# A change to a kernel

A Trainium2 kernel in raw Bass. Each change is traced through the code before it is run; then its result is given, and at the end why.

## The inputs

From the reference program:

~~~python
kernel_name = 'mk_gnn_resnorm_d2_gnn_r32_e8f6f0'
~~~

The reference program's inputs, by name, type and shape:

~~~text
x: float32 [512, 256]
src: int32 [16384]
dst: int32 [16384]
edge_attr_512: float32 [16384, 512]
L0_gnn_m0_w: float32 [512, 256]
L0_gnn_m0_b: float32 [256]
L0_gnn_m1_w: float32 [256, 256]
L0_gnn_m1_b: float32 [256]
L0_gnn_m2_w: float32 [256, 256]
L0_gnn_m2_b: float32 [256]
L0_gnn_d0_w: float32 [256, 1024]
L0_gnn_d0_b: float32 [1024]
L0_gnn_d1_w: float32 [1024, 1024]
L0_gnn_d1_b: float32 [1024]
L0_gnn_d2_w: float32 [1024, 256]
L0_gnn_d2_b: float32 [256]
L0_gnn_ln1_g: float32 [256]
L0_gnn_ln1_b: float32 [256]
L0_gnn_ln2_g: float32 [256]
L0_gnn_ln2_b: float32 [256]
L1_gnn_Wq: float32 [256, 256]
L1_gnn_Wk: float32 [256, 256]
L1_gnn_Wv: float32 [256, 256]
L1_gnn_O_w: float32 [256, 256]
L1_gnn_O_b: float32 [256]
L1_gnn_ln1_w: float32 [256]
L1_gnn_ln1_b: float32 [256]
L1_gnn_f1_w: float32 [256, 512]
L1_gnn_f1_b: float32 [512]
L1_gnn_f2_w: float32 [512, 256]
L1_gnn_f2_b: float32 [256]
L1_gnn_ln2_w: float32 [256]
L1_gnn_ln2_b: float32 [256]
L1_gnn_gru_w_ih: float32 [256, 768]
L1_gnn_gru_w_hh: float32 [256, 768]
L1_gnn_gru_b_ih: float32 [768]
L1_gnn_gru_b_hh: float32 [768]
~~~

## The kernel

This version passes the check below. Parts that the changes do not touch are left out, as marked.

~~~python
from contextlib import ExitStack
import concourse.bass as bass
from concourse import mybir
F32 = mybir.dt.float32
F32R = mybir.dt.float32r
BF16 = mybir.dt.bfloat16
FP16 = mybir.dt.float16
I32 = mybir.dt.int32
ALU = mybir.AluOpType
ACT = mybir.ActivationFunctionType
AX_X = mybir.AxisListType.X
P = 128
N = 512
H = 256
E = 16384
EIN = 512
D = 1024
HEADS = 8
DH = H // HEADS
BLK = 512
TB = BLK // P
NBLK = E // BLK
KE = EIN // P
KH = H // P
KD = D // P
NC = N // P
LN_EPS = 1e-5
WINDOW = 4
PACK_BITS = 12
RSQRT_SEED = 0x5F3759DF - (1 << 22)
COLS = {}
# ... lines 32 to 36 left out
NCOLS = _at
ROWS = {}
# ... lines 39 to 44 left out
NROWS = _at
def gnn_kernel(nc, x_rows_d, edges_d, src_d, dst_d, w0_d, w1_d, w2_d, m2b_d, cols_d, rows_d, d0_d, d1_d, d2_d,
               wqk_d, wv_d, wo_d, f1_d, f2_d, wih_d, whh_d, out_d):
    ctx = ExitStack()
    with ctx:
        mem = [ctx]
        def sb(name, shape, dt=F32):
            return mem[0].enter_context(nc.sbuf_tensor(name, shape, dt))
        def sem(name):
            return ctx.enter_context(nc.semaphore(name))
# ... lines 55 to 90 left out
        src_unit = sb("src_unit", [P, E // P])
        packed = w_raw[:, 0:2 * N].bitcast(I32).rearrange("p (r n) -> p r n", r=2)
        part = w_raw[:, 2 * N:4 * N].bitcast(I32).rearrange("p (r n) -> p r n", r=2)
        edge_mem.close()
        node_mem = ExitStack()
        mem[0] = node_mem
        rows = sb("rows", [P, NROWS])
        res = sb("res", [P, NC, H])
        hat = sb("hat", [P, NC, H])
        stats = sb("stats", [P, NC, 6])
        mean_var = sb("mean_var", [P, NC, 2])
        half_var = sb("half_var", [P, NC])
        rstd = sb("rstd", [P, NC])
        sq = sb("sq", [P, NC])
        h_rows = sb("h_rows", [P, NC, H])
        skip = sb("skip", [P, NC, H])
        skip2 = sb("skip2", [P, NC, H])
        xp = sb("xp", [P, NC, H])
        act_T = sb("act_T", [P, KH, N])
        bias_sum = sb("bias_sum", [P, 2, H])
        node_mlp_mem = ExitStack()
        mem[0] = node_mlp_mem
        d_T = sb("d_T", [P, 4, N])
        d0_hi = sb("d0_hi", [P, KD, N], F32R)
        d0_lo = sb("d0_lo", [P, KD, N], F32R)
        d1_hi = sb("d1_hi", [P, KD, N], F32R)
        d1_lo = sb("d1_lo", [P, KD, N], F32R)
        d1w_hi = sb("d1w_hi", [P, 2, KD, P], F32R)
        d1w_lo = sb("d1w_lo", [P, 2, KD, P], F32R)
        d2w_hi = sb("d2w_hi", [P, KD, H], F32R)
        d2w_lo = sb("d2w_lo", [P, KD, H], F32R)
        sum_T = d_T[:, 0:KH]
        d2_w = d0_w[:].rearrange("p k (j n) -> p (k j) n", n=H)
        node_mlp_mem.close()
        second_mem = ExitStack()
        mem[0] = second_mem
        prod2 = sb("prod2", [P, HEADS * HEADS * DH])
        wqk = sb("wqk", [P, KH, 2 * H])
        wv = sb("wv", [P, KH, H])
        wo = sb("wo", [P, KH, H])
        f1_w = sb("f1_w", [P, KH, 2 * H])
        f2_w = sb("f2_w", [P, 4, H])
        w_ih = sb("w_ih", [P, KH, 3 * H])
        w_hh = sb("w_hh", [P, KH, 3 * H])
        w_rz = sb("w_rz", [P, KH, 2 * H])
        qk_rows = sb("qk_rows", [P, NC, 2 * H])
        v_rows = sb("v_rows", [P, NC, H])
        prod01 = sb("prod01", [P, 2, HEADS * HEADS * DH])
        probs = sb("probs", [P, NC, HEADS, HEADS])
        top = sb("top", [P, NC * HEADS])
        total = sb("total", [P, NC * HEADS])
        x1 = sb("x1", [P, NC, H])
        b_gru = sb("b_gru", [P, 4 * H])
        b_gru_hi = sb("b_gru_hi", [P, 4 * H], F32R)
        b_gru_lo = sb("b_gru_lo", [P, 4 * H], F32R)
        ones = sb("ones", [P, P], F32R)
        cand = sb("cand", [P, NC, H])
        f1_T = sb("f1_T", [P, 4, N])
        prod = (prod01[:, 0], prod01[:, 1], prod2[:], f1_T[:].rearrange("p k n -> p (k n)"))
        rz = prod01[:, 0].rearrange("p (c n) -> p c n", c=NC)
        one_less_z = prod01[:, 1, 0:NC * H].rearrange("p (c f) -> p c f", c=NC)
        kept = prod01[:, 1, NC * H:].rearrange("p (c f) -> p c f", c=NC)
        second_mem.close()
        node_mem.close()
        mem[0] = ctx
        ps = ctx.enter_context(nc.psum_tensor("ps", [P, 8, 512], F32))
        SUM, CNT = 4, 6
        SCORE_BANK, OUT_BANK = (2, 6, 2), (0, 1, 3)
        GRU_BANKS = (0, 4, 6, 0)
        CHUNKS = (range(0, NC // 2), range(NC // 2, NC))
        NH = N // 2
        HALF = (slice(0, NH), slice(NH, N))
        def col(name, i):
            at, _ = COLS[name]
            return cols[:, at + i:at + i + 1]
        def span(name):
            at, size = ROWS[name]
            return at, at + size
        def row(name, lo=0, n=None):
            at, size = ROWS[name]
            return rows[:, at + lo:at + lo + (n or size)]
        def product_rows(c):
            return ps[:, 4 + c, 0:H]
        def sum_rows(c):
            return ps[:, (0, 1, CNT, CNT + 1)[c], 0:H]
        def turned_bank(half, k):
            return ps[:, 2 + half, k * NH:(k + 1) * NH]
        def row_half(r):
            return r.rearrange("p (a f) -> p a f", a=1).to_broadcast([P, NC // 2, H])
        def bias_row(i):
            return bias_sum[:, i]
        def row_all(name):
            return row(name).rearrange("p (a f) -> p a f", a=1).to_broadcast([P, NC, H])
        x_loaded = [sem("x_loaded0"), sem("x_loaded1")]
        x0_loaded = [sem("x0_loaded0"), sem("x0_loaded1")]
        w_loaded = [sem(f"w_loaded{g}") for g in range(4)]
        m2b_loaded, idx_loaded, x0_hi_done = sem("m2b_loaded"), sem("idx_loaded"), sem("x0_hi_done")
        cols_loaded, early_loaded, rows_loaded = sem("cols_loaded"), sem("early_loaded"), sem("rows_loaded")
        d2_loaded, second_loaded = sem("d2_loaded"), sem("second_loaded")
        iota_ready = sem("iota_ready")
        ident_zero, ident_ready = sem("ident_zero"), sem("ident_ready")
        w_hi_done, w_split = sem("w_hi_done"), sem("w_split")
        idx_step = sem("idx_step")
        x_hi_done, x_lo_done = sem("x_hi_done"), sem("x_lo_done")
        l0_done, l1_done, l2_done = sem("l0_done"), sem("l1_done"), sem("l2_done")
        gelu0, gelu1, gelu2 = sem("gelu0"), sem("gelu1"), sem("gelu2")
        lo0_done, lo1_done, lo2_done = sem("lo0_done"), sem("lo1_done"), sem("lo2_done")
        m2_biased = sem("m2_biased")
        hot_ready, tile_summed = sem("hot_ready"), sem("tile_summed")
        count_out, count_step = sem("count_out"), sem("count_step")
        sum_scaled, sum_turned = sem("sum_scaled"), sem("sum_turned")
        hat_ready, hat_turned, act_ready = sem("hat_ready"), sem("hat_turned"), sem("act_ready")
        skip_ready = sem("skip_ready")
        d0_done, d1_done, d2_done = sem("d0_done"), sem("d1_done"), sem("d2_done")
        gelu_out, gelu_split = sem("gelu_out"), sem("gelu_split")
        d1w_hi_done, d1w_split = sem("d1w_hi_done"), sem("d1w_split")
        d2w_hi_done, d2w_split = sem("d2w_hi_done"), sem("d2w_split")
        qkv_done, qkv_out = sem("qkv_done"), sem("qkv_out")
        scores_ready, exp_done = sem("scores_ready"), sem("exp_done")
        prod_ready, prod_summed = sem("prod_ready"), sem("prod_summed")
        x1_out, x1_ready, gathered = sem("x1_out"), sem("x1_ready"), sem("gathered")
        rz_weights = sem("rz_weights")
        bias_sums, b_hi_done, b_split = sem("bias_sums"), sem("b_hi_done"), sem("b_split")
        o_done, f1_done, f1_relu, f2_done = sem("o_done"), sem("f1_done"), sem("f1_relu"), sem("f2_done")
        gru_done, rz_sig = sem("gru_done"), sem("rz_sig")
        cand_ready, cand_tanh = sem("cand_ready"), sem("cand_tanh")
        out_ready, out_stored = sem("out_ready"), sem("out_stored")
        dve_step = sem("dve_step")
        W = [slice(g * KH * H, (g + 1) * KH * H) for g in range(4)]
        K_HALF = (slice(0, KE // 2), slice(KE // 2, KE))
        block = ctx.enter_context(nc.Block())
        def wait(eng, s, value):
            if not isinstance(value, int) or value > 0:
                eng.wait_ge(s, value)
        LEAD = 2
        ROUNDS = (NBLK - LEAD - 2) // WINDOW
        class Iteration:
            def __init__(self, b, rnd=None):
                self.b, self.rnd = b, rnd
                self.phase, self.par = b % WINDOW, b % 2
            def count(self, per_block, more=0):
                fixed = per_block * self.b + more
                return fixed if self.rnd is None else self.rnd * (WINDOW * per_block) + fixed
            def windows(self, per_window, more=0):
                fixed = per_window * (self.b // WINDOW) + more
                return fixed if self.rnd is None else self.rnd * per_window + fixed
            def first(self):
                return self.rnd is None and self.b == 0
            def has(self, back=0):
                return self.rnd is not None or 0 <= self.b - back < NBLK
        def iterations(eng, one):
            for b in range(LEAD):
                one(Iteration(b))
            with eng.Fori(0, ROUNDS) as rnd:
                for j in range(WINDOW):
                    one(Iteration(LEAD + j, rnd))
            for b in range(LEAD + ROUNDS * WINDOW, NBLK + 1):
                one(Iteration(b))
        def bank0(it):
            return 2 * it.par
        def bank1(it):
            return 2 - 2 * it.par
        @block.sync
        def _(sp):
            def load_x(b, par, split):
                wait(sp, x_lo_done, split)
                src = edges_d[b] if isinstance(b, int) else edges_d[bass.ds(b, 1)].rearrange("a p n -> p (a n)")
                sp.dma_start(x_raw[:, par].rearrange("p k e -> p (k e)"), src).then_inc(x_loaded[par], 16)
            for g, (ws, ks) in enumerate(zip(W[:2], K_HALF)):
                sp.dma_start(w_raw[:, ws], w0_d[:, ws]).then_inc(w_loaded[g], 16)
                sp.dma_start(x_raw[:, 0, ks].rearrange("p k e -> p (k e)"),
                             edges_d[0][:, ks.start * BLK:ks.stop * BLK]).then_inc(x0_loaded[g], 16)
            sp.dma_start(w_raw[:, W[2]], w1_d).then_inc(w_loaded[2], 16)
            sp.dma_start(w_raw[:, W[3]], w2_d).then_inc(w_loaded[3], 16)
            load_x(1, 1, 0)
            with sp.Fori(0, (NBLK - 2) // 2) as g:
                for par in range(2):
                    load_x(g * 2 + (2 + par), par, g * 4 + (2 + 2 * par))
            sp.dma_start(x_rows[:].rearrange("p c f -> p (c f)"), x_rows_d).then_inc(early_loaded, 16)
            sp.dma_start(d0_w[:].rearrange("p a b -> p (a b)"), d0_d).then_inc(early_loaded, 16)
            sp.dma_start(d1_w[:].rearrange("p a b -> p (a b)"), d1_d).then_inc(early_loaded, 16)
            sp.wait_ge(tile_summed, E // P)
            sp.wait_ge(count_step, 1 + 8 * (NBLK // WINDOW))
            sp.dma_start(rows[:], rows_d.to_broadcast([P, NROWS])).then_inc(rows_loaded, 16)
            sp.wait_ge(d0_done, 2 * KD)
            sp.dma_start(d2_w, d2_d.rearrange("p (a b) -> p a b", b=H)).then_inc(d2_loaded, 16)
            sp.wait_ge(d1_done, KD)
            for dst, src in ((wqk, wqk_d), (wv, wv_d), (w_ih, wih_d), (w_hh, whh_d), (wo, wo_d), (f1_w, f1_d), (f2_w, f2_d)):
                sp.dma_start(dst[:].rearrange("p a b -> p (a b)"), src).then_inc(second_loaded, 16)
            for c in range(NC):
                sp.wait_ge(out_ready, c + 1)
                sp.dma_start(out_d[c], hat[:, c]).then_inc(out_stored, 16)
            sp.wait_ge(out_stored, 16 * NC)
        SECOND = 16 * 7
        @block.gpsimd
        def _(pool):
# ... lines 287 to 293 left out
            for i, (norm_bias, bias) in enumerate((("ln1_b", "d2_b"), ("t_ln1_b", "f2_b"))):
                pool.tensor_tensor(bias_sum[:, i], row(norm_bias), row(bias), ALU.add).then_inc(bias_sums, 2)
            pool.wait_ge(second_loaded, SECOND)
            pool.tensor_tensor(w_rz[:], w_ih[:, :, 0:2 * H], w_hh[:, :, 0:2 * H], ALU.add).then_inc(rz_weights, 1)
            one = slice(0, 1)
# ... lines 299 to 303 left out
        def _(act):
            act.dma_start(src_i[:], src_d).then_inc(idx_loaded, 16)
            act.dma_start(dst_i[:], dst_d).then_inc(idx_loaded, 16)
            act.dma_start(cols[:], cols_d).then_inc(cols_loaded, 16)
            act.dma_start(m2b[:].rearrange("p a f -> p (a f)"), m2b_d.to_broadcast([P, 2 * H])).then_inc(m2b_loaded, 16)
            for g, ws in enumerate(W):
                act.wait_ge(w_loaded[g], 16)
                nc.scalar.activation(w_hi[:, ws], w_raw[:, ws], ACT.Copy).then_inc(w_hi_done, 1)
                if g < 2:
                    act.wait_ge(x0_loaded[g], 16)
                    nc.scalar.activation(x_hi[:, 0, K_HALF[g]], x_raw[:, 0, K_HALF[g]], ACT.Copy).then_inc(x0_hi_done, 1)
            act.wait_ge(cols_loaded, 16)
            def edge(it):
# ... lines 317 to 323 left out
                if it.has():
                    for done, lo_done, read, out, out_hi, bank, bias, signal in (
                            (l0_done, lo0_done, l1_done, m0, m0_hi, bank0(it), "m0_b", gelu0),
                            (l1_done, lo1_done, l2_done, m1, m1_hi, bank1(it), "m1_b", gelu1)):
                        for m in range(KH):
                            act.wait_ge(done, it.count(2, m + 1))
                            wait(act, lo_done, it.count(2, m - 1))
                            nc.scalar.activation(out[:, m], ps[:, bank + m], ACT.Gelu, bias=col(bias, m))
                            wait(act, read, it.count(2, 0))
                            nc.scalar.activation(out_hi[:, m], ps[:, bank + m], ACT.Gelu,
                                                 bias=col(bias, m)).then_inc(signal, 1)
                if it.phase == 0 and it.has(1):
                    act.wait_ge(tile_summed, it.count(4, 0))
                    act.wait_ge(count_step, it.windows(8, -7))
                    for r in range(2):
                        nc.scalar.activation(packed[:, r], ps[:, CNT + r], ACT.Copy).then_inc(count_out, 1)
            iterations(act, edge)
            turned = [0]
            def affine(half, scale, bias):
                turned[0] += 1
                act.wait_ge(hat_turned, turned[0])
                for k in range(KH):
                    out, src = act_T[:, k, HALF[half]], turned_bank(half, k)
                    if scale:
                        nc.scalar.activation(out, src, ACT.Identity, bias=col(bias, k),
                                             scale=col(scale, k)).then_inc(act_ready, 1)
                    else:
                        nc.scalar.activation(out, src, ACT.Copy).then_inc(act_ready, 1)
            def round_d1w(m):
                if m >= 2:
                    act.wait_ge(d1_done, m - 1)
                nc.scalar.activation(d1w_hi[:, m % 2], d1_w[:, :, m * P:(m + 1) * P], ACT.Copy).then_inc(d1w_hi_done, 1)
            def gelu_split_out(i, out, bias, hi):
                if i >= 4:
                    act.wait_ge(gelu_split, i - 3)
                nc.scalar.activation(d_T[:, i % 4, 0:hi.shape[-1]], out, ACT.Gelu, bias=bias)
                nc.scalar.activation(hi, out, ACT.Gelu, bias=bias).then_inc(gelu_out, 1)
            act.wait_ge(early_loaded, 48)
            round_d1w(0)
            round_d1w(1)
            affine(0, "ln1_g", "ln1_b")
            for i in range(2 * KD):
                half, m = divmod(i, KD)
                if i == 2:
                    affine(1, "ln1_g", "ln1_b")
                act.wait_ge(d0_done, i + 1)
                gelu_split_out(i, ps[:, 4 + m % 4, 0:NH], col("d0_b", m), d0_hi[:, m, HALF[half]])
            for m in range(KD):
                act.wait_ge(d1_done, m + 1)
                gelu_split_out(2 * KD + m, ps[:, m % 4], col("d1_b", m), d1_hi[:, m])
                if m + 2 < KD:
                    round_d1w(m + 2)
                if m in (3, 4):
                    act.wait_ge(d2_loaded, 16)
                    ks = slice((m - 3) * 4, (m - 3) * 4 + 4)
                    nc.scalar.activation(d2w_hi[:, ks], d2_w[:, ks], ACT.Copy).then_inc(d2w_hi_done, 1)
            def qkv(c):
                act.wait_ge(qkv_done, c + 1)
                nc.scalar.activation(qk_rows[:, c], ps[:, c % 2], ACT.Copy).then_inc(qkv_out, 1)
                nc.scalar.activation(v_rows[:, c], ps[:, 4 + c % 2, 0:H], ACT.Copy).then_inc(qkv_out, 1)
            def exponential(c, at):
                act.wait_ge(scores_ready, at)
                nc.scalar.activation(probs[:, c], probs[:, c], ACT.Exp, scale=float(DH) ** -0.5).then_inc(exp_done, 1)
            def sums_out(c, at):
                act.wait_ge(prod_summed, at)
                nc.scalar.activation(x1[:, c], ps[:, OUT_BANK[c], 0:H], ACT.Copy).then_inc(x1_out, 1)
            affine(0, None, None)
            qkv(0)
            qkv(1)
            affine(1, None, None)
            exponential(0, 1)
            exponential(1, 2)
            qkv(2)
            qkv(3)
            sums_out(0, 3)
            exponential(3, 3)
            exponential(2, 4)
            sums_out(1, 5)
            sums_out(2, 6)
            act.wait_ge(bias_sums, 7)
            nc.scalar.activation(b_gru_hi[0:1], b_gru[0:1], ACT.Copy).then_inc(b_hi_done, 1)
            for half in range(2):
                affine(half, None, None)
            for half in range(2):
                affine(half, "t_ln1_w", "t_ln1_b")
                for pair in range(2):
                    act.wait_ge(f1_done, 2 * half + pair + 1)
                    for m in (2 * pair, 2 * pair + 1):
                        nc.scalar.activation(f1_T[:, m, HALF[half]], ps[:, pair, (m % 2) * NH:(m % 2 + 1) * NH], ACT.Relu,
                                             bias=col("f1_b", m)).then_inc(f1_relu, 1)
            affine(0, "t_ln2_w", "t_ln2_b")
            for c in range(NC):
                if c == 1:
                    affine(1, "t_ln2_w", "t_ln2_b")
                act.wait_ge(gru_done, c + 1)
                nc.scalar.activation(rz[:, c], ps[:, GRU_BANKS[c]], ACT.Sigmoid)
                nc.scalar.activation(one_less_z[:, c], ps[:, GRU_BANKS[c], H:2 * H], ACT.Sigmoid,
                                     scale=-1.0).then_inc(rz_sig, 1)
                if c:
                    act.wait_ge(cand_ready, c)
                    nc.scalar.activation(cand[:, c - 1], cand[:, c - 1], ACT.Tanh).then_inc(cand_tanh, 1)
            act.wait_ge(cand_ready, NC)
            nc.scalar.activation(cand[:, NC - 1], cand[:, NC - 1], ACT.Tanh).then_inc(cand_tanh, 1)
        @block.vector
        def _(dve):
            def split_x(par, landed, freed):
                dve.wait_ge(x_loaded[par], landed)
                wait(dve, l0_done, freed)
                nc.vector.tensor_copy(x_hi[:, par], x_raw[:, par]).then_inc(x_hi_done, 1)
            def rest_x(par, half, rounded, at):
                dve.wait_ge(rounded, at)
                ks = slice(2 * half, 2 * half + 2)
                nc.vector.tensor_tensor(x_lo[:, par, ks], x_raw[:, par, ks], x_hi[:, par, ks].bitcast(F32),
                                        ALU.subtract).then_inc(x_lo_done, 1)
            def rest_w(g):
                dve.wait_ge(w_hi_done, g + 1)
                nc.vector.tensor_tensor(w_lo[:, W[g]], w_raw[:, W[g]], w_hi[:, W[g]].bitcast(F32),
                                        ALU.subtract).then_inc(w_split, 1)
            for g in range(2):
# ... lines 443 to 460 left out
            def hot(it, t):
                wait(dve, tile_summed, it.count(4, t - 7))
                at = bass.ds(it.count(4, t), 1)
                nc.vector.tensor_scalar(dst_hot[:, it.par, t], iota[:], dst_f[:, at], None, ALU.is_equal)
                nc.vector.tensor_scalar(pack_hot[:, it.par, t], iota[:, 0:2 * P], src_in[:, at], src_unit[:, at],
                                        ALU.is_equal, ALU.mult)
                nc.vector.tensor_scalar(src_hot[:, it.par, t], iota[:], src_f[:, at], None,
                                        ALU.is_equal).then_inc(hot_ready, 1)
            def rest(it, m, gelu, x, hi, lo, signal, back):
                dve.wait_ge(gelu, it.count(2, m + 1 - 2 * back))
                nc.vector.tensor_tensor(lo[:, m], x[:, m], hi[:, m].bitcast(F32), ALU.subtract).then_inc(signal, 1)
            def unpack(it, r):
                dve.wait_ge(count_out, it.windows(2, r - 1))
                dve.wait_ge(count_step, it.windows(8, 4 * r - 7))
                nc.vector.tensor_scalar(part[:, 0], packed[:, r], (1 << PACK_BITS) - 1, None,
                                        ALU.bitwise_and).then_inc(count_step, 1)
                nc.vector.tensor_scalar(part[:, 1], packed[:, r], PACK_BITS, None,
                                        ALU.logical_shift_right).then_inc(count_step, 1)
                for q in range(2):
                    dve.wait_ge(count_step, it.windows(8, 4 * r + q - 6))
                    s = 2 * q + r
                    nc.vector.tensor_tensor(count[:, s], count[:, s], part[:, q], ALU.add).then_inc(count_step, 1)
# ... lines 483 to 520 left out
            def step(ins):
                steps[0] += 1
                ins.then_inc(dve_step, 1)
                return steps[0]
            def link(ins):
                dve.wait_ge(dve_step, step(ins))
            def moments(chunks):
                cs = slice(chunks[0], chunks[-1] + 1)
                for c in chunks:
                    ins = nc.vector.bn_aggr(mean_var[:, c], stats[:, c])
                link(ins)
                link(nc.vector.tensor_scalar(half_var[:, cs], mean_var[:, cs, 1], LN_EPS, 0.5, ALU.add, ALU.mult))
                link(nc.vector.tensor_scalar(rstd[:, cs].bitcast(I32), half_var[:, cs].bitcast(I32), -0.5,
                                             float(RSQRT_SEED), ALU.mult, ALU.add))
                for _ in range(3):
                    for c in chunks:
                        one = slice(c, c + 1)
                        ins = nc.vector.scalar_tensor_tensor(sq[:, one], rstd[:, one], half_var[:, one], rstd[:, one],
                                                             ALU.mult, ALU.mult)
                    link(ins)
                    link(nc.vector.scalar_tensor_tensor(rstd[:, cs], sq[:, cs], 1.5, rstd[:, cs], ALU.subtract, ALU.mult,
                                                        reverse0=True))
            def normed(src, out, c):
                return nc.vector.tensor_scalar(out[:, c], src[:, c], mean_var[:, c, 0:1], rstd[:, c:c + 1],
                                               ALU.subtract, ALU.mult)
            def sums_and_stats(chunks, done, product, add):
                written = []
                for c in chunks:
                    dve.wait_ge(done, c + 1)
                    written.append(step(nc.vector.tensor_tensor(res[:, c], product(c), add[:, c], ALU.add)))
                for c, at in zip(chunks, written):
                    dve.wait_ge(dve_step, at)
                    ins = nc.vector.bn_stats(stats[:, c], res[:, c])
                link(ins)
            def norm(half, done, product, add):
                sums_and_stats(CHUNKS[half], done, product, add)
                moments(CHUNKS[half])
                hats_written(half, lambda c: normed(res, hat, c))
            hats = [0]
            def hats_written(half, one):
                for c in CHUNKS[half]:
                    one(c).then_inc(hat_ready, 1)
                hats[0] += len(CHUNKS[half])
            def rows_after(half, weight, bias, add, hat_count):
                dve.wait_ge(hat_ready, hat_count)
                cs = slice(2 * half, 2 * half + 2)
                out = skip if add else h_rows
                link(nc.vector.tensor_tensor(out[:, cs], hat[:, cs], row_half(row(weight)), ALU.mult))
                nc.vector.tensor_tensor(out[:, cs], out[:, cs], row_half(add if add else row(bias)), ALU.add).then_inc(skip_ready, 1)
                skips[0] += 1
            skips = [0]
            def rest_d1w(m):
                dve.wait_ge(d1w_hi_done, m + 1)
                nc.vector.tensor_tensor(d1w_lo[:, m % 2], d1_w[:, :, m * P:(m + 1) * P], d1w_hi[:, m % 2].bitcast(F32),
                                        ALU.subtract).then_inc(d1w_split, 1)
            def rest_gelu(i, n, hi, lo):
                dve.wait_ge(gelu_out, i + 1)
                nc.vector.tensor_tensor(lo, d_T[:, i % 4, 0:n], hi.bitcast(F32), ALU.subtract).then_inc(gelu_split, 1)
            dve.wait_ge(tile_summed, E // P)
            for m in range(KH):
                nc.vector.tensor_scalar(sum_T[:, m], ps[:, SUM + m], 1.0 / 30.0, None, ALU.mult).then_inc(sum_scaled, 1)
            dve.wait_ge(early_loaded, 48)
            for half in range(2):
                norm(half, sum_turned, sum_rows, x_rows)
            for i in range(2 * KD):
                half, m = divmod(i, KD)
                rest_gelu(i, NH, d0_hi[:, m, HALF[half]], d0_lo[:, m, HALF[half]])
                if i in (4, 10):
                    rest_d1w(i // 10)
            for r in range(2):
                unpack(Iteration(NBLK), r)
            for m in range(KD):
                rest_gelu(2 * KD + m, N, d1_hi[:, m], d1_lo[:, m])
                if m + 2 < KD:
                    rest_d1w(m + 2)
                if m == 2:
                    dve.wait_ge(rows_loaded, 16)
                    dve.wait_ge(bias_sums, 4)
                    for half in range(2):
                        rows_after(half, "ln1_g", None, bias_row(0), hats[0])
                    link(nc.vector.tensor_tensor(skip2[:], x_rows[:], row_all("ln2_b"), ALU.add))
                if m in (3, 4):
                    dve.wait_ge(d2w_hi_done, m - 2)
                    ks = slice((m - 3) * 4, (m - 3) * 4 + 4)
                    nc.vector.tensor_tensor(d2w_lo[:, ks], d2_w[:, ks], d2w_hi[:, ks].bitcast(F32),
                                            ALU.subtract).then_inc(d2w_split, 1)
            dve.wait_ge(skip_ready, skips[0])
            def between_norms(chunks):
                marks = [step(nc.vector.scalar_tensor_tensor(res[:, c], res[:, c], mean_var[:, c, 0:1], row("ln2_g"),
                                                             ALU.subtract, ALU.mult)) for c in chunks]
                for i, c in enumerate(chunks):
                    dve.wait_ge(dve_step, marks[i])
                    marks[i] = step(nc.vector.scalar_tensor_tensor(res[:, c], res[:, c], rstd[:, c:c + 1], skip2[:, c],
                                                                   ALU.mult, ALU.add))
                for i, c in enumerate(chunks):
                    dve.wait_ge(dve_step, marks[i])
                    ins = nc.vector.bn_stats(stats[:, c], res[:, c])
                link(ins)
            sums_and_stats(CHUNKS[0], d2_done, product_rows, skip)
            moments(CHUNKS[0])
            between_norms(CHUNKS[0])
            sums_and_stats(CHUNKS[1], d2_done, product_rows, skip)
            moments(range(NC))
            hats_written(0, lambda c: normed(res, xp, c))
            between_norms(CHUNKS[1])
            moments(CHUNKS[1])
            hats_written(1, lambda c: normed(res, xp, c))
            pairs = [P, HEADS, HEADS, DH]
            def score_products(c):
                dve.wait_ge(qkv_out, 2 * c + 2)
                q = qk_rows[:, c, 0:H].rearrange("p (h a d) -> p h a d", h=HEADS, a=1).to_broadcast(pairs)
                k = qk_rows[:, c, H:2 * H].rearrange("p (a g d) -> p a g d", a=1, g=HEADS).to_broadcast(pairs)
                view = prod[c].rearrange("p (d h g) -> p h g d", h=HEADS, g=HEADS)
                return nc.vector.tensor_tensor(view, q, k, ALU.mult)
            def scores(c, at):
                dve.wait_ge(prod_summed, at)
                part_sums = ps[:, SCORE_BANK[c], 0:H].rearrange("p (d r) -> p r d", d=4)
                link(nc.vector.tensor_reduce(probs[:, c].rearrange("p h g -> p (h g)"), part_sums, AX_X, ALU.add))
            def each_g(t, c):
                return t[:, c * HEADS:(c + 1) * HEADS].rearrange("p (r a) -> p r a", a=1).to_broadcast([P, HEADS, HEADS])
            def less_top(c):
                link(nc.vector.tensor_reduce(top[:, c * HEADS:(c + 1) * HEADS], probs[:, c], AX_X, ALU.max))
                nc.vector.tensor_tensor(probs[:, c], probs[:, c], each_g(top, c), ALU.subtract).then_inc(scores_ready, 1)
            def softmax(c, at):
                dve.wait_ge(exp_done, at)
                one = slice(c * HEADS, (c + 1) * HEADS)
                link(nc.vector.tensor_reduce(total[:, one], probs[:, c], AX_X, ALU.add))
                link(nc.vector.reciprocal(total[:, one], total[:, one]))
                link(nc.vector.tensor_tensor(probs[:, c], probs[:, c], each_g(total, c), ALU.mult))
            def out_products(c):
                sm = probs[:, c].rearrange("p h (g a) -> p g h a", a=1).to_broadcast(pairs)
                v = v_rows[:, c].rearrange("p (g a d) -> p g a d", a=1, g=HEADS).to_broadcast(pairs)
                nc.vector.tensor_tensor(prod[c].rearrange("p (g h d) -> p g h d", h=HEADS, g=HEADS), sm, v,
                                        ALU.mult).then_inc(prod_ready, 1)
            score_products(0).then_inc(prod_ready, 1)
            score_products(1).then_inc(prod_ready, 1)
            for c in range(2):
                scores(c, c + 1)
                less_top(c)
                softmax(c, c + 1)
                if c == 0:
                    out_products(c)
                    nc.vector.tensor_tensor(skip[:, 0:2], xp[:, 0:2], row_half(row("O_b")), ALU.add)
            score_products(2).then_inc(prod_ready, 1)
            out_products(1)
            link(score_products(3))
            link(nc.vector.tensor_reduce(probs[:, 3].rearrange("p h g -> p (h g)"),
                                         prod[3].rearrange("p (d r) -> p r d", d=DH), AX_X, ALU.add))
            less_top(3)
            softmax(3, 3)
            scores(2, 4)
            less_top(2)
            softmax(2, 4)
            out_products(2)
            dve.wait_ge(hat_ready, hats[0])
            nc.vector.tensor_tensor(skip[:, 2:4], xp[:, 2:4], row_half(row("O_b")), ALU.add)
            sm = probs[:, 3].rearrange("p h (a g) -> p h a g", a=1).to_broadcast([P, HEADS, DH, HEADS])
            v = v_rows[:, 3].rearrange("p (a g d) -> p a d g", a=1, g=HEADS).to_broadcast([P, HEADS, DH, HEADS])
            view = prod[3].rearrange("p (h d g) -> p h d g", h=HEADS, d=DH)
            link(nc.vector.tensor_tensor(view, sm, v, ALU.mult))
            nc.vector.tensor_reduce(x1[:, 3].rearrange("p (h d) -> p h d", h=HEADS), view, AX_X,
                                    ALU.add).then_inc(x1_ready, 1)
            dve.wait_ge(x1_ready, 1)
            dve.wait_ge(x1_out, NC - 1)
            dve.wait_ge(b_hi_done, 1)
            nc.vector.tensor_scalar(ones[0:1], ident[0:1], 0.0, 1.0, ALU.mult, ALU.add)
            nc.vector.tensor_tensor(b_gru_lo[0:1], b_gru[0:1], b_gru_hi[0:1].bitcast(F32), ALU.subtract).then_inc(b_split, 1)
            for half in range(2):
                dve.wait_ge(gathered, half + 1)
                hats_written(half, lambda c: nc.vector.tensor_tensor(hat[:, c], x1[:, c], product_rows(c), ALU.mult))
            for half in range(2):
# ... lines 692 to 698 left out
            def candidate_in(c):
                dve.wait_ge(rz_sig, c + 1)
                bank = GRU_BANKS[c] + 1
                at = step(nc.vector.tensor_tensor(cand[:, c], ps[:, bank, H:2 * H], rz[:, c, 0:H], ALU.mult))
                kept_at = step(nc.vector.tensor_tensor(kept[:, c], h_rows[:, c], rz[:, c, H:2 * H], ALU.mult))
                dve.wait_ge(dve_step, at)
                nc.vector.tensor_tensor(cand[:, c], cand[:, c], ps[:, bank, 0:H], ALU.add).then_inc(cand_ready, 1)
                dve.wait_ge(dve_step, kept_at)
                link(nc.vector.tensor_tensor(kept[:, c], kept[:, c], xp[:, c], ALU.add))
            def gru_out(c):
                dve.wait_ge(cand_tanh, c + 1)
                link(nc.vector.tensor_tensor(res[:, c], one_less_z[:, c], cand[:, c], ALU.mult))
                link(nc.vector.tensor_tensor(res[:, c], res[:, c], kept[:, c], ALU.add))
                step(nc.vector.bn_stats(stats[:, c], res[:, c]))
            def last_norm(half):
                dve.wait_ge(dve_step, steps[0])
                moments(CHUNKS[half])
                for c in CHUNKS[half]:
                    normed(res, hat, c).then_inc(out_ready, 1)
# ... lines 718 to 726 left out
        def _(pe):
            def w(n, k, m, part):
                at = ((0, KE, KE + KH)[n] + k) * H
                return part[:, at + m * P:at + (m + 1) * P]
            def passes(a_hi, a_lo, b_hi, b_lo):
                return (a_hi, b_hi), (a_hi, b_lo), (a_lo, b_hi)
            def layer(it, n, bank, hi, lo, chunks, free, free_count, in_ready, in_count, done):
                for m in range(KH):
                    wait(pe, free, it.count(*free_count(m)))
                    for k in range(chunks):
                        if m == 0:
                            for s, value in in_ready(k):
                                pe.wait_ge(s, value)
                        ops = passes(w(n, k, m, w_hi), w(n, k, m, w_lo), hi[:, k], lo[:, k])
                        for i, (a, b) in enumerate(ops):
                            last = nc.tensor.matmul(ps[:, bank + m], a, b, start=(k == 0 and i == 0),
                                                    stop=(k == chunks - 1 and i == 2))
                    last.then_inc(done, 1)
# ... lines 745 to 781 left out
            def edge(it):
# ... lines 783 to 797 left out
                if it.has():
                    messages(it)
            def keep_warm(products, bank):
                for _ in range(products):
                    nc.tensor.matmul(ps[:, bank, 0:P], ident[:], ident[:], start=True, stop=True)
            pe.wait_ge(ident_ready, 1)
            keep_warm(16, 0)
# ... lines 805 to 816 left out
            def turn_rows(src, half):
                for i, c in enumerate(CHUNKS[half]):
                    hats[0] += 1
                    pe.wait_ge(hat_ready, hats[0])
                    for k in range(KH):
                        last = nc.tensor.transpose(turned_bank(half, k)[:, i * P:(i + 1) * P], src[:, c, k * P:(k + 1) * P],
                                                   ident[:])
                last.then_inc(hat_turned, 1)
                acts[0] += KH
                return acts[0]
            def to_columns(weights, chunks, m, rhs, half, out):
                for k in range(chunks):
                    last = nc.tensor.matmul(out, weights[:, k, m * P:(m + 1) * P], rhs[:, k, HALF[half]], start=(k == 0),
                                            stop=(k == chunks - 1))
                return last
            def to_rows(lhs, chunks, weights, half, done):
                for c in CHUNKS[half]:
                    for k in range(chunks):
                        last = nc.tensor.matmul(product_rows(c), lhs[:, k, c * P:(c + 1) * P], weights[:, k],
                                                start=(k == 0), stop=(k == chunks - 1))
                    last.then_inc(done, 1)
            pe.wait_ge(early_loaded, 48)
            turned = [turn_rows(hat, 0), None]
            for i in range(2 * KD):
                half, m = divmod(i, KD)
                if i == 2:
                    turned[1] = turn_rows(hat, 1)
                if m == 0:
                    pe.wait_ge(act_ready, turned[half])
                if i >= 4:
                    pe.wait_ge(gelu_out, i - 3)
                to_columns(d0_w, KH, m, act_T, half, ps[:, 4 + m % 4, 0:NH]).then_inc(d0_done, 1)
            for m in range(KD):
                if m >= 4:
                    pe.wait_ge(gelu_out, 2 * KD + m - 3)
                pe.wait_ge(d1w_split, m + 1)
                for k in range(KD):
                    if m == 0:
                        pe.wait_ge(gelu_split, KD + k + 1)
                    ops = passes(d1w_hi[:, m % 2, k], d1w_lo[:, m % 2, k], d0_hi[:, k], d0_lo[:, k])
                    for i, (a, b) in enumerate(ops):
                        last = nc.tensor.matmul(ps[:, m % 4], a, b, start=(k == 0 and i == 0),
                                                stop=(k == KD - 1 and i == 2))
                last.then_inc(d1_done, 1)
            pe.wait_ge(d2w_split, 2)
            for c in range(NC):
                for k in range(KD):
                    if c == 0:
                        pe.wait_ge(gelu_split, 2 * KD + k + 1)
                    e = slice(c * P, (c + 1) * P)
                    ops = passes(d1_hi[:, k, e], d1_lo[:, k, e], d2w_hi[:, k], d2w_lo[:, k])
                    for i, (a, b) in enumerate(ops):
                        last = nc.tensor.matmul(product_rows(c), a, b, start=(k == 0 and i == 0),
                                                stop=(k == KD - 1 and i == 2))
                last.then_inc(d2_done, 1)
            keep_warm(14, 0)
            turned = [turn_rows(xp, 0), None]
            pe.wait_ge(second_loaded, SECOND)
            def qkv(c):
                pe.wait_ge(act_ready, turned[c // 2])
                if c >= 2:
                    pe.wait_ge(qkv_out, 2 * c - 2)
                for bank, weights, width in ((c % 2, wqk, 2 * H), (4 + c % 2, wv, H)):
                    for k in range(KH):
                        last = nc.tensor.matmul(ps[:, bank, 0:width], act_T[:, k, c * P:(c + 1) * P], weights[:, k],
                                                start=(k == 0), stop=(k == KH - 1))
                last.then_inc(qkv_done, 1)
            sums = [0]
            def add_up(c, bank):
                sums[0] += 1
                pe.wait_ge(prod_ready, sums[0])
                for j in range(HEADS):
                    last = nc.tensor.matmul(ps[:, bank, 0:H], ident[:], prod[c][:, j * H:(j + 1) * H],
                                            start=(j == 0), stop=(j == HEADS - 1))
                last.then_inc(prod_summed, 1)
            def gather(s):
                if s < NC - 1:
                    pe.wait_ge(x1_out, s + 1)
                else:
                    pe.wait_ge(x1_ready, 1)
                for c in range(NC):
                    last = nc.tensor.matmul(product_rows(c), count[:, s, c * P:(c + 1) * P], x1[:, s], start=(s == 0),
                                            stop=(s == NC - 1))
                    if s == NC - 1 and c % 2:
                        last.then_inc(gathered, 1)
            qkv(0)
            qkv(1)
            add_up(0, SCORE_BANK[0])
            turned[1] = turn_rows(xp, 1)
            add_up(1, SCORE_BANK[1])
            qkv(2)
            qkv(3)
            pe.wait_ge(qkv_out, 2 * NC)
            add_up(0, OUT_BANK[0])
            add_up(2, SCORE_BANK[2])
            add_up(1, OUT_BANK[1])
            pe.wait_ge(count_step, 1 + 8 * (NBLK // WINDOW))
            gather(0)
            add_up(2, OUT_BANK[2])
            for s in range(1, NC):
                gather(s)
            for half in range(2):
                pe.wait_ge(act_ready, turn_rows(hat, half))
                to_rows(act_T, KH, wo, half, o_done)
            turned = [turn_rows(hat, 0), None]
            for half in range(2):
                pe.wait_ge(act_ready, turned[half])
                for pair in range(2):
                    for m in (2 * pair, 2 * pair + 1):
                        last = to_columns(f1_w, KH, m, act_T, half, ps[:, pair, (m % 2) * NH:(m % 2 + 1) * NH])
                    last.then_inc(f1_done, 1)
                for c in CHUNKS[half]:
                    if c == 1:
                        turned[1] = turn_rows(hat, 1)
                    for k in range(4):
                        if c == CHUNKS[half][0]:
                            pe.wait_ge(f1_relu, 4 * half + k + 1)
                        last = nc.tensor.matmul(product_rows(c), f1_T[:, k, c * P:(c + 1) * P], f2_w[:, k],
                                                start=(k == 0), stop=(k == 3))
                    last.then_inc(f2_done, 1)
            pe.wait_ge(rz_weights, 1)
            pe.wait_ge(b_split, 1)
            turned = [turn_rows(hat, 0), None]
            for c in range(NC):
# ... lines 941 to 943 left out
                if GRU_BANKS[c] in GRU_BANKS[:c]:
                    before = GRU_BANKS.index(GRU_BANKS[c])
                    pe.wait_ge(rz_sig, before + 1)
                    pe.wait_ge(cand_ready, before + 1)
                bank = GRU_BANKS[c]
                for i, at in ((0, 0), (1, 2 * H)):
                    for part in (b_gru_hi, b_gru_lo):
                        nc.tensor.matmul(ps[:, bank + i], ones[0:1], part[0:1, at:at + 2 * H], start=(part is b_gru_hi),
                                         stop=False, skip_group_check=True)
                for k in range(KH):
                    nc.tensor.matmul(ps[:, bank], act_T[:, k, c * P:(c + 1) * P], w_rz[:, k], start=False,
                                     stop=(k == KH - 1), skip_group_check=True)
                for at, wn in ((0, w_ih), (H, w_hh)):
                    for k in range(KH):
                        last = nc.tensor.matmul(ps[:, bank + 1, at:at + H], act_T[:, k, c * P:(c + 1) * P],
                                                wn[:, k, 2 * H:3 * H], start=False, stop=(k == KH - 1),
                                                skip_group_check=True)
                last.then_inc(gru_done, 1)
def kernel(**inputs):
# ... lines 963 to 966 left out
    def chunked(w):
        return np.ascontiguousarray(w.reshape(-1, P, w.shape[1]).transpose(1, 0, 2).reshape(P, -1))
# ... lines 969 to 976 left out
    data = [
# ... lines 978 to 986 left out
        ("d0", chunked(a[L0 + "d0_w"])), ("d1", chunked(a[L0 + "d1_w"])), ("d2", chunked(a[L0 + "d2_w"])),
        ("wqk", chunked(np.concatenate([a[L1 + "Wq"], a[L1 + "Wk"]], axis=1))), ("wv", chunked(a[L1 + "Wv"])),
        ("wo", chunked(a[L1 + "O_w"])), ("f1", chunked(a[L1 + "f1_w"])), ("f2", chunked(a[L1 + "f2_w"])),
        ("wih", chunked(a[L1 + "gru_w_ih"])), ("whh", chunked(a[L1 + "gru_w_hh"])),
    ]
    nc = bacc.Bacc("TRN2", target_bir_lowering=False, num_devices=1)
    aps = [nc.dram_tensor(f"in_{n}_dram", v.shape, mybir.dt.from_np(v.dtype), kind="ExternalInput").ap() for n, v in data]
    out = nc.dram_tensor("out_dram", (NC, P, H), F32, kind="ExternalOutput").ap()
# ... lines 995 to 998 left out
~~~

## The check

Each version is built for the chip and then run in the instruction-level simulator with its race detector on. The run must end, and the outputs must be finite and agree with the reference within bounds. A version can fail by a data race, a semaphore race, a deadlock, NaN or inf, wrong values, a read of memory that it has not written, or a refusal by the build. The simulator fills memory that was never written with NaN and refuses most reads of bytes that still belong to an earlier tile.

## Change 1, to the kernel above

~~~diff
--- before.py
+++ after.py
@@ -146,6 +146,7 @@
         ones = sb("ones", [P, P], F32R)
         cand = sb("cand", [P, NC, H])
         f1_T = sb("f1_T", [P, 4, N])
+        wqk_turned = sb("wqk_turned", [P, KH, 2 * H])
         prod = (prod01[:, 0], prod01[:, 1], prod2[:], f1_T[:].rearrange("p k n -> p (k n)"))
         rz = prod01[:, 0].rearrange("p (c n) -> p c n", c=NC)
         one_less_z = prod01[:, 1, 0:NC * H].rearrange("p (c f) -> p c f", c=NC)
@@ -210,6 +211,7 @@
         prod_ready, prod_summed = sem("prod_ready"), sem("prod_summed")
         x1_out, x1_ready, gathered = sem("x1_out"), sem("x1_ready"), sem("gathered")
         rz_weights = sem("rz_weights")
+        wqk_ready = sem("wqk_ready")
         bias_sums, b_hi_done, b_split = sem("bias_sums"), sem("b_hi_done"), sem("b_split")
         o_done, f1_done, f1_relu, f2_done = sem("o_done"), sem("f1_done"), sem("f1_relu"), sem("f2_done")
         gru_done, rz_sig = sem("gru_done"), sem("rz_sig")
@@ -381,6 +383,10 @@
                 act.wait_ge(qkv_done, c + 1)
                 nc.scalar.activation(qk_rows[:, c], ps[:, c % 2], ACT.Copy).then_inc(qkv_out, 1)
                 nc.scalar.activation(v_rows[:, c], ps[:, 4 + c % 2, 0:H], ACT.Copy).then_inc(qkv_out, 1)
+            act.wait_ge(second_loaded, SECOND)
+            nc.scalar.activation(wqk_turned[:].rearrange("p k (t d h) -> p (k t) d h", t=2, h=HEADS),
+                                 wqk[:].rearrange("p k (t h d) -> p (k t) d h", t=2, h=HEADS),
+                                 ACT.Copy).then_inc(wqk_ready, 1)
             def exponential(c, at):
                 act.wait_ge(scores_ready, at)
                 nc.scalar.activation(probs[:, c], probs[:, c], ACT.Exp, scale=float(DH) ** -0.5).then_inc(exp_done, 1)
@@ -626,11 +632,12 @@
             moments(CHUNKS[1])
             hats_written(1, lambda c: normed(res, xp, c))
             pairs = [P, HEADS, HEADS, DH]
+            score_pairs = [P, DH, HEADS, HEADS]
             def score_products(c):
                 dve.wait_ge(qkv_out, 2 * c + 2)
-                q = qk_rows[:, c, 0:H].rearrange("p (h a d) -> p h a d", h=HEADS, a=1).to_broadcast(pairs)
-                k = qk_rows[:, c, H:2 * H].rearrange("p (a g d) -> p a g d", a=1, g=HEADS).to_broadcast(pairs)
-                view = prod[c].rearrange("p (d h g) -> p h g d", h=HEADS, g=HEADS)
+                q = qk_rows[:, c, 0:H].rearrange("p (d h a) -> p d h a", h=HEADS, a=1).to_broadcast(score_pairs)
+                k = qk_rows[:, c, H:2 * H].rearrange("p (d a g) -> p d a g", a=1, g=HEADS).to_broadcast(score_pairs)
+                view = prod[c].rearrange("p (d h g) -> p d h g", h=HEADS, g=HEADS)
                 return nc.vector.tensor_tensor(view, q, k, ALU.mult)
             def scores(c, at):
                 dve.wait_ge(prod_summed, at)
@@ -872,11 +879,12 @@
             keep_warm(14, 0)
             turned = [turn_rows(xp, 0), None]
             pe.wait_ge(second_loaded, SECOND)
+            pe.wait_ge(wqk_ready, 1)
             def qkv(c):
                 pe.wait_ge(act_ready, turned[c // 2])
                 if c >= 2:
                     pe.wait_ge(qkv_out, 2 * c - 2)
-                for bank, weights, width in ((c % 2, wqk, 2 * H), (4 + c % 2, wv, H)):
+                for bank, weights, width in ((c % 2, wqk_turned, 2 * H), (4 + c % 2, wv, H)):
                     for k in range(KH):
                         last = nc.tensor.matmul(ps[:, bank, 0:width], act_T[:, k, c * P:(c + 1) * P], weights[:, k],
                                                 start=(k == 0), stop=(k == KH - 1))
~~~

### Trace

1. The hunks, in order.
- A new SBUF tensor `wqk_turned`, [P, KH, 2H] F32, is allocated last in `second_mem`.
- A new semaphore `wqk_ready` is added.
- The ACT stream gains a wait on `second_loaded` and one `activation` Copy from `wqk` into `wqk_turned`, with (h d) permuted to (d h). It incs `wqk_ready`.
- `score_products` on DVE reads `qk_rows[:, c]` as (d h) and (d g), and writes `prod[c]` in d, h, g order.
- PE waits `wqk_ready` 1 before `qkv`, and `qkv` uses `wqk_turned` in place of `wqk`.

2. Size of the new tensor and of its region. HEADS*HEADS*DH = 8*8*32 = 2048. Bytes per partition in `second_mem`, with running ends:
- prod2 8192; wqk 12288; wv 14336; wo 16384; f1_w 20480; f2_w 24576.
- w_ih 30720; w_hh 36864; w_rz 40960; qk_rows 49152; v_rows 53248; prod01 69632.
- probs 70656; top and total 70912; x1 75008; b_gru 79104; b_gru_hi 83200; b_gru_lo 87296.
- ones 87808; cand 91904; f1_T 100096; `wqk_turned` 104192.

`node_mlp_mem` is opened and closed just before, under the same `node_mem`, so it has the same base:
- d_T 8192; d0_hi 24576; d0_lo 40960; d1_hi 57344; d1_lo 73728.
- d1w_hi 81920; d1w_lo 90112; d2w_hi 98304; d2w_lo 106496.

The second region's end, 104192, stays below 106496, so the peak does not grow. Space is no ground for a refusal.

3. Which earlier bytes the new tensor sits on. `wqk_turned` is [100096, 104192) relative to that base, and `d2w_lo` is [98304, 106496). The new tensor is therefore bytes 1792 to 5888 of `d2w_lo`. One k of `d2w_lo` is 256*4 = 1024 bytes, so it covers part of k=1, all of k=2..4 and part of k=5. Does anything order the new write after the last use of `d2w_lo`?

4. Uses of `d2w_lo`. DVE writes it: `nc.vector.tensor_tensor(d2w_lo[:, ks], ...).then_inc(d2w_split, 1)` at m = 3 and 4. PE reads it in the d2 loop: `ops = passes(d1_hi[:, k, e], d1_lo[:, k, e], d2w_hi[:, k], d2w_lo[:, k])`, for c = 0..3 and k = 0..7. The second pass of each k takes `b_lo`. The last read at k=5 falls in c=3, just before the fourth `last.then_inc(d2_done, 1)`.

5. What the new ACT instruction waits for. The stream before it is the loop `for m in range(KD)`.
- At m=7 it waits `d1_done` 8, and in `gelu_split_out(23, ...)` it waits `gelu_split` 20.
- Next comes `act.wait_ge(second_loaded, SECOND)` with SECOND = 112, then the Copy.
- The seven loads are issued by sp after `sp.wait_ge(d1_done, KD)`. That count is reached when the d1 matmuls finish, before the first d2 matmul.
- No printed wait on this path names `d2_done`. The next ACT wait that implies it is `affine(0, None, None)` on `hat_turned`, and that comes after the Copy.

6. Can a hidden chain order PE's d2 reads before the Copy? ACT's inputs here are `d1_done`, `gelu_split`, `d2_loaded` and `second_loaded`. `gelu_split` 20 comes from DVE after `rest_gelu(19)`, that is m=3 of the d1 layer. None of these is incremented after a d2 matmul. In the other direction, PE waits `gelu_split` up to `2 * KD + k + 1` = 24, which places ACT's gelu 23 before the d2 products but says nothing about the later Copy. The reads and the write are unordered. The Trainium skill's overview page says that the engines run in parallel and synchronize only through semaphores, and that unsynced concurrent access to the same memory is a real hazard.

7. Do the two also meet in time? The loads carry 4096+2048+6144+6144+2048+4096+4096 = 28672 bytes on each of 128 partitions, about 3.67 MB, roughly 10 µs at HBM rate. They begin at `d1_done` 8. The d2 loop is 4*8*3 = 96 matmuls of width 256, after gelu 23 and its split. The times are of the same order, so overlap is plausible. A detector of unordered accesses needs only the missing edge.

8. The DVE side of the same bytes. The m=4 write covers k=4..7, bytes 4096 to 8192, which overlaps the new tensor in 4096 to 5888. It follows `rest_gelu(20)`, the 21st `gelu_split`, while ACT waited only for 20. Hence this DVE write and the Copy are unordered too, although the DVE write is early in practice.

9. Is the older neighbour `f1_T`, [91904, 100096), exposed in the same way? Its first use is `prod[3]` in `score_products(3)`, after `dve.wait_ge(qkv_out, 8)`. That implies `qkv`, which PE issues after d2 and whose inputs need `hat_ready` from the `d2_done` sums. `f1_T` is closed by `qkv_out`; the new tensor has no such wait.

10. Source of the Copy. `wqk` is at [8192, 12288), over `d0_hi`, and its load follows `d1_done` 8, when the last reads of `d0_hi` are finished. All seven loads add 16 each, so 112 means that every one has landed. The source is sound.

11. Operand shapes. In "p k (t d h) -> p (k t) d h", k steps 512 elements and t steps 256, so (k t) merges into one dim of 4 with step 256. The source view "p k (t h d) -> p (k t) d h" gives [4, 32, 8] as well. Both are partition plus three dims in SBUF, F32, which ScalarE reads and writes.

12. Arithmetic of the permutation. Columns of q become d*8+h and of k d*8+g. `"p (d h a) -> p d h a"` with h=8, a=1 has d=32, broadcast to [P, 32, 8, 8]. `prod[c]` keeps layout d, h, g, so `add_up` over eight slices of 256 and `scores` with d=4 see the same contents as before. `prod[3]` with "p (d r)" also agrees. Values would be right with intact `d2w_lo`.

13. Progress. PE waits `wqk_ready` 1 after `turn_rows(xp, 0)`. ACT raises it needing only the loads, which need `d1_done`, so no cycle forms. The semaphore has one increment and one wait, so it is not ambiguous.

14. Weighing. The fault met first is the unordered pair: ACT's Copy into `wqk_turned` against PE's d2 reads of `d2w_lo` in the same bytes, with the DVE write of `d2w_lo` as a second pair. The missing order holds on every schedule. Wrong values would follow only on schedules where the Copy lands early. The forecast is that the race detector reports a data race.

Verdict before the run: it fails with a data race (chance of passing: 5 in 100).

### Result

The version failed with a data race.

~~~text
RaceCondition: Single-core race (core 0)
WRITE(wqk_turned) without proper synchronization with prior op READ(d2w_lo) which is PE instruction #3031, but this WRITE is only synchronized with PE instructions through #2954.
Prior Instruction I-3166 :  PE Matmult out=[dt.float32@ps_set+3584:[[4096, 128], [1, 256]]] in=[dt.float32r@d2w_lo_set+256:[[2048, 128], [1, 256]], dt.float32r@d1_hi_set+896:[[4096, 128], [1, 128]]] start_tensor_calc=False stop_tensor_calc=False tile_size=(128, 128) tile_position=(0, 0) 
Current Instruction I-556 : ACT Activation wait:S[second_loaded]>=112 out=[dt.float32@wqk_turned_set:[[1024, 128], [1, 1024]]] in=[dt.float32@wqk_set:[[1024, 128], [256, 4], [1, 32], [32, 8]], 0, 1, 0] func=ActivationFunctionType.Copy  update:S[wqk_ready]++1
~~~

## Trying a fix

Steps 3 to 6 found it. I-556 is the Copy; I-3166 reads `d2w_lo` at +256 beside `d1_hi` at +896, so k=1, c=3. PE #3031 lies 77 after #2954, matching the 77th d2 matmul. The Copy must wait for all four `d2_done`.

~~~diff
--- before.py
+++ after.py
@@ -384,4 +384,5 @@
                 nc.scalar.activation(qk_rows[:, c], ps[:, c % 2], ACT.Copy).then_inc(qkv_out, 1)
                 nc.scalar.activation(v_rows[:, c], ps[:, 4 + c % 2, 0:H], ACT.Copy).then_inc(qkv_out, 1)
+            act.wait_ge(d2_done, NC)
             act.wait_ge(second_loaded, SECOND)
             nc.scalar.activation(wqk_turned[:].rearrange("p k (t d h) -> p (k t) d h", t=2, h=HEADS),
~~~

The fourth `d2_done` follows every d2 matmul, and PE waited `d2w_split` 2 before them, so both the reads and the DVE writes of `d2w_lo` precede the Copy. `d2_done` ends at 4, so no later increment disturbs the wait. ACT owes nothing to the d2 products after gelu 23, so no cycle forms. No tensor is added. The remaining risk is a fault in the permuted operands that the race hid; steps 11 and 12 make it small. Chance of passing: 93 in 100.

The patched version passed the check.

The pass confirms that a wait on `d2_done` closes the race and that the permuted operands agree with the reference; the patched version was not run on a chip. It cures the fault and keeps the permuted operands; the Copy can no longer overlap the d2 products. "must wait for all four `d2_done`" is too strict: a Copy after `affine(0, None, None)` would be ordered through `hat_turned`, untested.

## Why change 1 failed

The deciding rule is the Trainium skill's architecture page: engines are ordered only by semaphores. Its TensorE page adds that matmuls complete in program order, so the fourth `d2_done` covers every d2 read. Before the change, no tensor of `second_mem` reached bytes 100096 to 104192. The bytes are physically shared, so a chip could be harmed too; whether the Copy lands early there was not tested.

The trace in hindsight. The forecast was right, by the real cause: steps 3 to 6 decided it, and step 2's byte sums recount correctly. Step 8 is false where it says "this DVE write and the Copy are unordered too". ACT waits `d1_done` 8; PE's eighth d1 group waits `d1w_split` 8; DVE gives that in `rest_d1w(7)` at m=5, after the m=4 write of `d2w_lo`. Step 14 repeats the error with "as a second pair".

Step 6 also overstates where gelu 23 stands, and step 7 repeats it: the wait for `gelu_split` 24 comes before k=7 of c=0, so the first 21 d2 matmuls need not follow gelu 23 or its split. This does not touch the verdict. Step 7's overlap in time stays a guess. Step 12's arithmetic is borne out by the patched version's pass.

To carry over. When a tensor is placed in a region that reuses closed memory, compute which old tensors lie under it, and check that its first write is ordered, directly or through a chain, after the last reads and writes of those bytes on every engine.
